# A change to a kernel

A Trainium2 kernel in raw Bass. Each change is traced through the code before it is run; then its result is given, and at the end why.

## The inputs

From the reference program:

~~~python
kernel_name = 'mk_macaron_d1_jaxref_r8_f735e7'
_drawn_inputs = setup_inputs
def setup_inputs(seed: int=0):
    np.random.seed(seed)
    _w = jnp.asarray
    def _L0_attn_setup():
        import jax, jax.numpy as jnp
        import numpy as np
        D_MODEL = 128
        N_HEADS = 16
        D_HEAD = D_MODEL // N_HEADS
        EPS = 1e-06
        B, N = (1, 256)
        def _phi(x):
            return jax.nn.elu(x) + 1.0
        def _split_heads(y, b, n):
            return y.reshape(b, n, N_HEADS, D_HEAD).transpose(0, 2, 1, 3)
        key = jax.random.key(seed)
        ks = jax.random.split(key, 10)
        s = 1.0 / np.sqrt(D_MODEL)
        return {'x': jax.random.normal(ks[0], (B, N, D_MODEL), dtype=jnp.float32), 'mask': jnp.tril(jnp.ones((N, N), dtype=bool)), 'Wq': jax.random.normal(ks[1], (D_MODEL, D_MODEL), dtype=jnp.float32) * s, 'bq': jax.random.normal(ks[2], (D_MODEL,), dtype=jnp.float32) * s, 'Wk': jax.random.normal(ks[3], (D_MODEL, D_MODEL), dtype=jnp.float32) * s, 'bk': jax.random.normal(ks[4], (D_MODEL,), dtype=jnp.float32) * s, 'Wv': jax.random.normal(ks[5], (D_MODEL, D_MODEL), dtype=jnp.float32) * s, 'bv': jax.random.normal(ks[6], (D_MODEL,), dtype=jnp.float32) * s, 'Wo': jax.random.normal(ks[7], (D_MODEL, D_MODEL), dtype=jnp.float32) * s, 'bo': jax.random.normal(ks[8], (D_MODEL,), dtype=jnp.float32) * s}
    _L0_attn_in = _L0_attn_setup()
    def _L0_ffn_setup():
        import jax, jax.numpy as jnp
        import numpy as np
        NUM_EXPERTS = 8
        TOP_K = 2
        B, S, D, DF = (4, 256, 128, 512)
        key = jax.random.key(seed)
        ks = jax.random.split(key, 5)
        scale_in = 1.0 / np.sqrt(D)
        scale_ff = 1.0 / np.sqrt(DF)
        return {'x': jax.random.normal(ks[0], (B, S, D), dtype=jnp.float32), 'Wg': jax.random.normal(ks[1], (D, NUM_EXPERTS), dtype=jnp.float32) * scale_in, 'W1': jax.random.normal(ks[2], (NUM_EXPERTS, D, DF), dtype=jnp.float32) * scale_in, 'b1': jnp.zeros((NUM_EXPERTS, DF), dtype=jnp.float32), 'W2': jax.random.normal(ks[3], (NUM_EXPERTS, DF, D), dtype=jnp.float32) * scale_ff, 'b2': jnp.zeros((NUM_EXPERTS, D), dtype=jnp.float32)}
    _L0_ffn_in = _L0_ffn_setup()
    _d = {'L0_attn_x': _L0_attn_in['x'], 'L0_attn_mask': _L0_attn_in['mask'], 'L0_attn_Wq': _L0_attn_in['Wq'], 'L0_attn_bq': _L0_attn_in['bq'], 'L0_attn_Wk': _L0_attn_in['Wk'], 'L0_attn_bk': _L0_attn_in['bk'], 'L0_attn_Wv': _L0_attn_in['Wv'], 'L0_attn_bv': _L0_attn_in['bv'], 'L0_attn_Wo': _L0_attn_in['Wo'], 'L0_attn_bo': _L0_attn_in['bo'], 'L0_ffn_Wg': _L0_ffn_in['Wg'], 'L0_ffn_W1': _L0_ffn_in['W1'], 'L0_ffn_b1': _L0_ffn_in['b1'], 'L0_ffn_W2': _L0_ffn_in['W2'], 'L0_ffn_b2': _L0_ffn_in['b2']}
    _x0 = _d['L0_attn_x']
    _d['L0_attn_x'] = jax.random.normal(jax.random.fold_in(jax.random.key(seed), 1), (1, 2048, 128), dtype=_x0.dtype)
    del _x0
    return _d
def setup_inputs(seed=0):
    import zlib
    import numpy as np
    out = dict(_drawn_inputs(seed))
    spreads = {'L0_ffn_b1': (0.0, 0.1), 'L0_ffn_b2': (0.0, 0.1)}
    factors = {'L0_attn_bq': 22.089, 'L0_attn_bk': 26.072, 'L0_attn_Wq': 3.116}
    for name, (base, spread) in spreads.items():
        noise = np.random.default_rng([zlib.crc32(name.encode()), seed]).standard_normal(out[name].shape)
        drawn = base * np.exp(spread * noise) if base else spread * noise
        out[name] = jnp.asarray(drawn.astype(out[name].dtype))
    for name, factor in factors.items():
        out[name] = (out[name] * factor).astype(out[name].dtype)
    return out
~~~

## The kernel

This version passes the check below. Parts that the changes do not touch are left out, as marked.

~~~python
from contextlib import ExitStack
import concourse.bass as bass
from concourse import mybir
F32 = mybir.dt.float32
F32R = mybir.dt.float32r
BF16 = mybir.dt.bfloat16
I32 = mybir.dt.int32
U32 = mybir.dt.uint32
ALU = mybir.AluOpType
ACT = mybir.ActivationFunctionType
AX = mybir.AxisListType
P = 128
RING = 3
def at_least(eng, sem, value):
    if isinstance(value, int) and value <= 0:
        return
    eng.wait_ge(sem, value)
def macaron_kernel(nc, x_d, Wq, bq, Wk, bk, Wv, bv, Wo, bo, Wg, W1b, W2, b2, out_d):
    T, D = x_d.shape[1], x_d.shape[2]
    E, DF = W2.shape[0], W2.shape[1]
    H, DH = 16, D // 16
    NT = T // P
    FC = DF // P
    TOPK = 2
    NS = (TOPK * T + E * (P - 1)) // P
    QD = 3 * D
    VE = DH + 1
    PAD = 2 * TOPK * T
    LN_EPS, ATT_EPS = 1e-5, 1e-6
    CH = 4
    NC = NT // CH
    HOTS = ((0, 8), (8, 16), (16, 20))
    ACT_Q, POOL_Q = 20, 30
    assert D == P and NS % RING == 0 and T & (T - 1) == 0
    with ExitStack() as ctx:
        def sb(name, shape, dt=F32):
            return ctx.enter_context(nc.sbuf_tensor(name, shape, dt))
        def sem(name):
            return ctx.enter_context(nc.semaphore(name))
        banks = ctx.enter_context(nc.psum_tensor("banks", [P, 8, 512], F32))
# ... lines 41 to 45 left out
        before = sb("before", [P, E, E])
        head_mask = sb("head_mask", [P, VE, H])
# ... lines 48 to 139 left out
        qk = sb("qk", [P, 2, 2 * P])
        vx = sb("vx", [P, 2, VE, H])
        qT = sb("qT", [P, 2, P])
        kv = sb("kv", [P, 2, DH, P])
        state = sb("state", [P, H * VE])
# ... lines 145 to 151 left out
        xn_rows = [nc.dram_tensor(f"xn_rows{f}", [T, D], F32).ap() for f in range(2)]
        y_rows = [nc.dram_tensor(f"y_rows{f}", [TOPK * T, D], F32).ap() for f in range(2)]
# ... lines 154 to 178 left out
        xa_sb, xa_ps, xaT_sb, qkv_ps = map(sem, ("xa_sb", "xa_ps", "xaT_sb", "qkv_ps"))
        neg_sb, exp_sb, over_sb, v_sb, phi_sb = map(sem, ("neg_sb", "exp_sb", "over_sb", "v_sb", "phi_sb"))
        qT_ps, qT_sb, kv_sb, prefix_ps = map(sem, ("qT_ps", "qT_sb", "kv_sb", "prefix_ps"))
        state_ps, state_sb = map(sem, ("state_ps", "state_sb"))
# ... lines 183 to 186 left out
        def y_bank(r): return banks[:, 5 + r, 0:P]
        def h_bank(r): return banks[:, 2 + r, :]
        w_allT_bank = banks[:, 1, 0:P]
        def xnT_bank(c): return banks[:, 2 + c, :]
        GATE_A = (NT // 2, NT - CH)
        def logit_bank(f, late): return banks[:, 0, 0:NT * E] if late else (banks[:, 4, QD:QD + NT * E] if f else banks[:, 6, 0:NT * E])
        before_bank = banks[:, 7, 0:NT * E]
        count_bank = banks[:, 1, 0:E]
# ... lines 195 to 197 left out
        xa_bank, qT_bank, xn_bank = banks[:, 5, 0:P], banks[:, 5, P:2 * P], banks[:, 5, 2 * P:3 * P]
        def xn_tail_bank(t): return banks[:, (1, 2, 3, 5)[t % 4], 0:P]
        inter_bank = banks[:, 3, 0:H * VE]
        proj_bank, m_bank = banks[:, 6, 0:P], banks[:, 6, P:2 * P]
        state_bank = banks[:, 7, 0:H * VE]
        def slots(eng, body):
            for r in range(RING):
                body(r, r)
            with eng.Fori(1, NS // RING - 1) as j:
                for r in range(RING):
                    body(j * RING + r, r)
            for r in range(RING):
                body(NS - RING + r, r)
        def tokens(eng, body):
            for i in range(2):
                body(i, i)
            with eng.Fori(1, NT // 2 - 1) as j:
                for r in range(2):
                    body(j * 2 + r, r)
            for i in (NT - 2, NT - 1):
                body(i, i % 2)
# ... lines 219 to 251 left out
                def stage(i, r):
                    e = sp.value_load(expert_i[0:1, bass.ds(i, 1)], min_val=0, max_val=E - 1)
                    at_least(sp, h_ps, base + i - RING + 1)
                    at_least(sp, h_biased, base + i - RING + 1)
                    sp.dma_start(w1b[:, r, :], W1b[bass.ds(e, 1), :, :].rearrange("a p n -> (a p) n")).then_inc(w1b_in[r], 16)
# ... lines 257 to 270 left out
        def _(pool):
# ... lines 272 to 275 left out
            g.memset(before[:, :, :], 1.0).then_inc(const_step, 1)
            g.memset(head_mask[:, :, :], 1.0).then_inc(const_step, 1)
            pool.wait_ge(const_step, 5)
            g.affine_select(out=ident[:, :], in_=ident[:, :], compare_op=ALU.not_equal, fill=1.0, base=0,
# ... lines 280 to 296 left out
            pool.wait_ge(const_step, 6)
            g.affine_select(out=head_mask[:, :, :], in_=head_mask[:, :, :], compare_op=ALU.is_ge, fill=0.0,
                            base=DH - 1, pattern=[[0, VE], [DH, H]], channel_multiplier=-1).then_inc(consts, 1)
            g.memset(tile_mask[:, :], 1.0).then_inc(const_step, 1)
# ... lines 301 to 311 left out
            pool.wait_ge(const_step, 14)
            g.memset(vx[:, :, :, :], 1.0).then_inc(consts, 1)
            g.memset(state[:, :], 0.0).then_inc(consts, 1)
            pool.wait_ge(b2_in, 16 * NT)
            g.tensor_tensor(b2_blk[:, :, :], b2_rep[:, :].unsqueeze(1).to_broadcast([P, NT, P]),
                            tile_mask[:, :].unsqueeze(2).to_broadcast([P, NT, P]), ALU.mult).then_inc(b2_blk_ready, 1)
            def ffn_moves(f):
                pool.wait_ge(hi_ready, f + 1)
                KT = TOPK * NT
                g.tensor_tensor(hi_val[:, :, 1, :], hi_hot[:, :, :],
                                pair_no[:, :].unsqueeze(2).to_broadcast([P, KT, NS]), ALU.mult).then_inc(pair_ready, 1)
                for q in range(POOL_Q, KT):
                    g.tensor_scalar(lo_hot[:, q, :], lane_no[:, :], lo_f[:, q:q + 1], None,
                                    ALU.is_equal).then_inc(pair_ready, 1)
                pool.wait_ge(xn_stored, 16 * (NC + NT * f))
                pool.wait_ge(table_ready, f + 1)
                lag = 7
                for n in range(NS + lag):
                    if n < NS:
                        at_least(pool, xg_ps, NS * f + n - RING + 1)
                        g.indirect_dma_start(
                            out=xg[:, n % RING, :], out_offset=None, in_=xn_rows[f][:, :],
                            in_offset=bass.IndirectOffsetOnAxis(ap=src_row[:, n:n + 1], axis=0),
                        ).then_inc(gathered[n % RING], 16)
                    i = n - lag
                    if i >= 0:
                        pool.wait_ge(y_sb, NS * f + i + 1)
                        g.indirect_dma_start(
                            out=y_rows[f][:, :],
                            out_offset=bass.IndirectOffsetOnAxis(ap=dst_row[:, i:i + 1], axis=0),
                            in_=y_tile[:, i % RING, :], in_offset=None,
                            bounds_check=TOPK * T - 1, oob_is_err=False,
                        ).then_inc(scattered[i % RING], 16)
            def reciprocal_root(k, a, b):
                pool.wait_ge(att_var, k + 1)
                g.tensor_tensor(rstd[:, a:b], var[:, a:b], minus_half[:, a:b], ALU.pow).then_inc(att_rstd, 1)
            def add_first(f):
                for t in range(0, NT, 2):
                    if t % CH == 0:
                        pool.wait_ge(b2_added, NC * f + t // CH + 1)
                    pool.wait_ge(y0_weighted, NT * f + t + 2)
                    g.tensor_tensor(y_back[:, 0, t:t + 2, :], y_back[:, 0, t:t + 2, :], x[:, t:t + 2, :],
                                    ALU.add).then_inc(x_first, 1)
                    if f == 0 and t == 2 * CH:
                        reciprocal_root(0, 0, CH)
            ffn_moves(0)
            add_first(0)
            def phi(i, r):
                pool.wait_ge(exp_sb, i + 1)
                pool.wait_ge(over_sb, i + 1)
                at_least(pool, local_sb, i - 1)
                at_least(pool, kv_sb, i - 1)
                at_least(pool, state_ps, i - 1)
                g.tensor_tensor(qk[:, r, :], over[:, r, :], expo[:, r, :], ALU.add).then_inc(phi_sb, 1)
            def outer(i, r):
                phi(i, r)
                pool.wait_ge(phi_sb, i + 1)
                pool.wait_ge(v_sb, i + 1)
                at_least(pool, prefix_ps, i - 1)
                k4 = qk[:, r, P:2 * P].rearrange("p (h d) -> p h d", h=H).unsqueeze(1).to_broadcast([P, DH, H, DH])
                v4 = vx[:, r, 0:DH, :].unsqueeze(3).to_broadcast([P, DH, H, DH])
                o4 = kv[:, r, :, :].rearrange("p e (h d) -> p e h d", h=H)
                g.tensor_tensor(o4, k4, v4, ALU.mult).then_inc(kv_sb, 1)
            def ln3_moments(j):
                pool.wait_ge(stats_ready, j * 2 + (NT + 2))
# ... lines 377 to 379 left out
                pool.wait_ge(ln3_step, j * 7 + 2)
                g.tensor_tensor(halves[:, :, :], halves[:, :, :], scales[:, :, :], ALU.mult).then_inc(ln3_step, 1)
                g.tensor_tensor(quarter_apart[:, :], apart[:, :], quarter[:, :], ALU.mult).then_inc(ln3_step, 1)
                pool.wait_ge(ln3_step, j * 7 + 4)
                g.tensor_tensor(apart[:, :], apart[:, :], quarter_apart[:, :], ALU.mult).then_inc(ln3_step, 1)
                g.tensor_tensor(var_2[:, :], halves[:, :, 1], eps_2[:, :], ALU.add).then_inc(ln3_step, 1)
                pool.wait_ge(ln3_step, j * 7 + 6)
# ... lines 387 to 389 left out
                pool.wait_ge(ln3_root, j + 1)
                g.tensor_tensor(shift_3[:, cols], halves[:, :, 0], rstd_3[:, cols], ALU.mult).then_inc(ln3_ready, 1)
            outer(0, 0)
            reciprocal_root(1, CH, NT)
# ... lines 394 to 405 left out
        def _(act):
            s = nc.scalar
            def ffn(f):
# ... lines 409 to 431 left out
                def rows(i, r):
                    act.wait_ge(xg_ps, base + i + 1)
                    at_least(act, h_ps, base + i - RING + 1)
                    s.copy(xgT[:, r, :], xg_bank).then_inc(xg_sb, 1)
                def step(i, r, lead=True):
                    if lead:
                        rows(i + 2, (r + 2) % RING)
                    act.wait_ge(h_biased, base + i + 1)
                    at_least(act, y_ps, base + i - RING + 1)
                    s.activation(h_act[:, r, :], h_pre[:, r, :], ACT.Gelu_apprx_tanh).then_inc(h_gelu, 1)
# ... lines 442 to 448 left out
                for r in range(RING):
                    step(NS - RING + r, r, lead=(r + 2 < RING))
                if f == 0:
                    s.activation(warm[:, :], gap[:, 0:1], ACT.Exp)
                act.wait_ge(w_allT_ps, f + 1)
                s.copy(w_allT[:, :], w_allT_bank).then_inc(w_allT_sb, 1)
                for t in range(NT):
                    if t % CH == 0:
                        act.wait_ge(y_loaded[t // CH], 16 * TOPK * (f + 1))
                    s.activation(y_back[:, 0, t, :], y_back[:, 0, t, :], ACT.Copy,
                                 scale=half_w[:, 0, t:t + 1]).then_inc(y0_weighted, 1)
            ffn(0)
            def norm_3(j, r):
                t = 2 * j + r
                act.wait_ge(ln3_ready, j + 1)
                if not (isinstance(j, int) and j == 0):
                    act.wait_ge(xnT_ps, t + (NC - 1))
                    act.wait_ge(xn_stored, t * 16 + 16 * (NC - 1))
                s.activation(xn_ring[:, r, :], x[:, bass.ds(t, 1), :].rearrange("p a d -> p (a d)"), ACT.Identity,
                             bias=shift_3[:, bass.ds(t, 1)], scale=rstd_3[:, bass.ds(t, 1)]).then_inc(xn_ready, 1)
            def turned_3(j, r, bank):
                act.wait_ge(xnT_ps, 2 * j + r + (NC + 1))
                s.copy(xnT[:, r * P:(r + 1) * P], bank).then_inc(xnT_sb, 1)
            def norm(i, r):
                if isinstance(i, int) and i == CH:
                    act.wait_ge(shift_ready, 2)
                at_least(act, xa_ps, i - 1)
                s.activation(xa[:, r, :], x[:, bass.ds(i, 1), :].rearrange("p a d -> p (a d)"), ACT.Identity,
                             bias=shift[:, bass.ds(i, 1)], scale=rstd[:, bass.ds(i, 1)]).then_inc(xa_sb, 1)
            def pre(i, r, gate=None):
                act.wait_ge(xa_ps, i + 1)
                if gate is not None:
                    turned_3(gate, r, xn_bank)
                at_least(act, qkv_ps, i - 1)
                s.copy(xaT[:, r, :], xa_bank).then_inc(xaT_sb, 1)
                act.wait_ge(qkv_ps, i + 1)
                at_least(act, exp_sb, i - 1)
                s.activation(neg[:, r, :], qkv_bank[:, 0:2 * P], ACT.Relu, scale=-1.0).then_inc(neg_sb, 1)
                at_least(act, kv_sb, i - 1)
                at_least(act, state_ps, i - 1)
                s.copy(vx[:, r, 0:DH, :], qkv_bank[:, 2 * P:QD].rearrange("p (h d) -> p d h", h=H)).then_inc(v_sb, 1)
                at_least(act, phi_sb, i - 1)
                s.activation(over[:, r, :], qkv_bank[:, 0:2 * P], ACT.Relu).then_inc(over_sb, 1)
                act.wait_ge(neg_sb, i + 1)
                s.activation(expo[:, r, :], neg[:, r, :], ACT.Exp, scale=-1.0).then_inc(exp_sb, 1)
            def post(i, r):
                act.wait_ge(m_ps, i + 1)
                at_least(act, proj_ps, i - 1)
                s.copy(mT[:, r, :], m_bank).then_inc(mT_sb, 1)
            act.wait_ge(consts, 14)
            act.wait_ge(shift_ready, 1)
            norm(0, 0)
            norm(1, 1)
            pre(0, 0)
            pre(1, 1)
            norm(2, 0)
            def attn(j, r, lead=True, last_norm=False):
                i = 2 * j + r
                known = isinstance(j, int)
                act.wait_ge(qT_ps, i + 1)
                at_least(act, inter_ps, i - 1)
                s.copy(qT[:, r, :], qT_bank).then_inc(qT_sb, 1)
                gate = None if known and j < 2 else j - 2
                if gate is not None:
                    norm_3(gate, r)
                if not (known and i == 0):
                    post(i - 1, 1 - r)
                if lead:
                    pre(i + 2, r, gate)
                else:
                    turned_3(gate, r, xn_bank)
                if not (known and i + 3 >= NT):
                    norm(i + 3, 1 - r)
            for j in range(2):
                for r in range(2):
                    attn(j, r)
            with act.Fori(2, NT // 2 - 2) as j:
                for r in range(2):
                    attn(j, r)
            for i in range(NT - 4, NT):
                attn(i // 2, i % 2, lead=(i < NT - 2))
            for r in range(2):
                norm_3(NT // 2 - 2, r)
            for r in range(2):
                turned_3(NT // 2 - 2, r, xn_tail_bank(r))
            post(NT - 1, (NT - 1) % 2)
            for r in range(2):
                norm_3(NT // 2 - 1, r)
            for r in range(2):
                turned_3(NT // 2 - 1, r, xn_tail_bank(2 + r))
            ffn(1)
        @block.vector
        def _(dve):
            v = nc.vector
            steps = [0]
            def link(ins):
                steps[0] += 1
                ins.then_inc(dve_step, 1)
                dve.wait_ge(dve_step, steps[0])
            def variance(a, b, done):
                me, mo = stats[:, a:b, 1], stats[:, a:b, 4]
                v.tensor_tensor(m_sum[:, a:b], me, mo, ALU.add).then_inc(dve_step, 1)
                v.tensor_tensor(v_sum[:, a:b], stats[:, a:b, 2], stats[:, a:b, 5], ALU.add).then_inc(dve_step, 1)
                steps[0] += 2
                link(v.tensor_tensor(m_dif[:, a:b], me, mo, ALU.subtract))
                v.tensor_scalar(mean[:, a:b], m_sum[:, a:b], 0.5, None, ALU.mult).then_inc(dve_step, 1)
                steps[0] += 1
                link(v.scalar_tensor_tensor(out=v_dif[:, a:b], in0=m_dif[:, a:b], scalar=0.25, in1=m_dif[:, a:b],
                                            op0=ALU.mult, op1=ALU.mult))
                link(v.scalar_tensor_tensor(out=v_dif[:, a:b], in0=v_sum[:, a:b], scalar=1.0 / D, in1=v_dif[:, a:b],
                                            op0=ALU.mult, op1=ALU.add))
                v.tensor_scalar(var[:, a:b], v_dif[:, a:b], LN_EPS, None, ALU.add).then_inc(done, 1)
            def attention_shift(k, a, b):
                dve.wait_ge(att_rstd, k + 1)
                v.scalar_tensor_tensor(out=shift[:, a:b], in0=mean[:, a:b], scalar=-1.0, in1=rstd[:, a:b],
                                       op0=ALU.mult, op1=ALU.mult).then_inc(shift_ready, 1)
            def gate_and_route(f):
                if f == 0:
                    dve.wait_ge(consts, 14)
                for late, (a, b) in enumerate(((0, GATE_A[f]), (GATE_A[f], NT))):
# ... lines 569 to 580 left out
                    link(v.tensor_reduce(rank[:, a:b, :], beats[:, a:b, :, :], AX.X, ALU.add))
                v.tensor_scalar(chosen[:, :, :], rank[:, :, :], float(TOPK), None, ALU.is_lt).then_inc(chosen_ready, 1)
                v.tensor_scalar(is_rank[:, 0, :, :], rank[:, :, :], 0.0, None, ALU.is_equal).then_inc(dve_step, 1)
                steps[0] += 1
                link(v.tensor_scalar(is_rank[:, 1, :, :], rank[:, :, :], 1.0, None, ALU.is_equal))
                dve.wait_ge(counts_ps, f + 1)
                link(v.tensor_copy(tiles_of[:, :], count_bank))
# ... lines 588 to 590 left out
                link(v.tensor_tensor(below[:, :, :], before[:, :, :],
                                     tiles_of[:, :].unsqueeze(1).to_broadcast([P, E, E]), ALU.mult))
                link(v.tensor_reduce(first_tile[:, :], below[:, :, :], AX.X, ALU.add))
                v.tensor_tensor(end_tile[:, :], first_tile[:, :], tiles_of[:, :], ALU.add).then_inc(dve_step, 1)
                steps[0] += 1
                link(v.tensor_scalar(first_tile[:, :], first_tile[:, :], float(P), None, ALU.mult))
                link(v.tensor_tensor(slot[:, :, :], before_bank.rearrange("p (t e) -> p t e", e=E),
                                     first_tile[:, :].unsqueeze(1).to_broadcast([P, NT, E]), ALU.add))
                link(v.tensor_tensor(picked[:, :, :, :], is_rank[:, :, :, :],
                                     slot[:, :, :].unsqueeze(1).to_broadcast([P, TOPK, NT, E]), ALU.mult))
                with nc.allow_low_precision(reason="whole numbers below 2 ** 24, summed in float32"):
                    link(v.tensor_reduce(pos_i[:, :], picked[:, :, :, :].rearrange("p k t e -> p (k t) e"),
                                         AX.X, ALU.add))
                v.tensor_scalar(hi_i[:, :], pos_i[:, :], 7, None, ALU.logical_shift_right).then_inc(dve_step, 1)
                steps[0] += 1
                link(v.tensor_scalar(lo_i[:, :], pos_i[:, :], P - 1, None, ALU.bitwise_and))
                v.tensor_copy(hi_f[:, :], hi_i[:, :]).then_inc(dve_step, 1)
                steps[0] += 1
# ... lines 609 to 611 left out
                KT = TOPK * NT
                v.tensor_tensor(hi_hot[:, :, :], slot_no[:, :].unsqueeze(1).to_broadcast([P, KT, NS]),
                                hi_f[:, :].unsqueeze(2).to_broadcast([P, KT, NS]), ALU.is_equal).then_inc(hi_ready, 1)
                dve.wait_ge(hi_ready, f + 1)
                v.tensor_scalar(hi_val[:, :, 0, :], hi_hot[:, :, :], own_lane[:, 0:1], None,
                                ALU.mult).then_inc(hot_ready, 1)
                for a, b in HOTS:
                    v.tensor_tensor(lo_hot[:, a:b, :], lane_no[:, :].unsqueeze(1).to_broadcast([P, b - a, P]),
                                    lo_f[:, a:b].unsqueeze(2).to_broadcast([P, b - a, P]),
                                    ALU.is_equal).then_inc(hot_ready, 1)
                both = logit[:, :, :].unsqueeze(1).to_broadcast([P, TOPK, NT, E])
                link(v.tensor_tensor(picked[:, :, :, :], is_rank[:, :, :, :], both, ALU.mult))
                link(v.tensor_reduce(top[:, :, :], picked[:, :, :, :], AX.X, ALU.add))
                v.tensor_tensor(gap[:, :], top[:, 1, :], top[:, 0, :], ALU.subtract).then_inc(gap_ready, 1)
                link(v.tensor_tensor(past[:, :, :], slot_no[:, :].unsqueeze(2).to_broadcast([P, NS, E]),
                                     end_tile[:, :].unsqueeze(1).to_broadcast([P, NS, E]), ALU.is_ge))
                link(v.tensor_reduce(expert_f[:, :], past[:, :, :], AX.X, ALU.add))
                v.tensor_scalar(expert_w[:, :], expert_f[:, :], float(E - 1), float(DF), ALU.min, ALU.mult).then_inc(dve_step, 1)
                steps[0] += 1
                v.tensor_scalar(expert_i[:, :], expert_f[:, :], float(E - 1), None, ALU.min).then_inc(experts_ready, 1)
                dve.wait_ge(back_ps, f + 1)
                link(v.tensor_copy(back[:, :], back_bank))
                v.tensor_scalar(empty[:, :], back[:, NS:2 * NS], 0.0, float(PAD), ALU.is_equal, ALU.mult).then_inc(dve_step, 1)
                steps[0] += 1
                link(v.scalar_tensor_tensor(out=row_f[:, :], in0=back[:, NS:2 * NS], scalar=float(P), in1=back[:, 0:NS],
                                            op0=ALU.mult, op1=ALU.add))
                link(v.scalar_tensor_tensor(out=dst_row[:, :], in0=row_f[:, :], scalar=-float(P), in1=empty[:, :],
                                            op0=ALU.add, op1=ALU.add))
                v.tensor_scalar(src_row[:, :], dst_row[:, :], T - 1, None, ALU.bitwise_and).then_inc(table_ready, 1)
                dve.wait_ge(gap_exp_ready, f + 1)
                link(v.tensor_scalar(gap_den[:, :], gap_exp[:, :], 1.0, 2.0, ALU.add, ALU.mult))
                link(v.reciprocal(half_w[:, 0, :], gap_den[:, :]))
                link(v.tensor_tensor(half_w[:, 1, :], half_w[:, 0, :], gap_exp[:, :], ALU.mult))
                link(v.tensor_tensor(w_pair[:, :, :, :], is_rank[:, :, :, :],
                                     half_w[:, :, :].unsqueeze(3).to_broadcast([P, TOPK, NT, E]), ALU.mult))
                v.tensor_tensor(w_all[:, :, :], w_pair[:, 0, :, :], w_pair[:, 1, :, :], ALU.add).then_inc(w_all_ready, 1)
            def experts(f):
                base = NS * f
                def hidden(i, r):
                    dve.wait_ge(h_ps, base + i + 1)
                    at_least(dve, h_gelu, base + i - RING + 1)
                    v.tensor_tensor(h_pre[:, r, :].rearrange("p (c n) -> p c n", c=FC),
                                    h_bank(r).rearrange("p (c n) -> p c n", c=FC),
                                    w1b[:, r, DF:DF + FC].unsqueeze(2).to_broadcast([P, FC, P]),
                                    ALU.add).then_inc(h_biased, 1)
                def output(j, r):
                    i = j * RING + r
                    dve.wait_ge(y_ps, base + i + 1)
                    at_least(dve, scattered[r], j * 16 + 16 * (NS // RING) * f)
                    v.tensor_copy(y_tile[:, r, :], y_bank(r)).then_inc(y_sb, 1)
                LAG = 2
# ... lines 663 to 666 left out
                with dve.Fori(1, NS // RING) as j:
                    for r in range(RING):
                        hidden(j * RING + r, r)
                        output(j if r >= LAG else j - 1, (r - LAG) % RING)
                output(NS // RING - 1, RING - 2)
                output(NS // RING - 1, RING - 1)
            def combine(f):
# ... lines 674 to 677 left out
                for t in range(NT):
                    dve.wait_ge(x_first, (NT * f + t) // 2 + 1)
                    v.scalar_tensor_tensor(out=x[:, t, :], in0=y_back[:, 1, t, :],
                                           scalar=half_w[:, 1, t:t + 1], in1=y_back[:, 0, t, :],
                                           op0=ALU.mult, op1=ALU.add).then_inc(x_final if f else x_mid, 1)
                    if f == 0 and t:
                        dve.wait_ge(x_mid, t)
                        v.bn_stats(stats[:, t - 1, :], x[:, t - 1, :]).then_inc(stats_ready, 1)
                        if t == CH:
                            dve.wait_ge(stats_ready, CH)
                            variance(0, CH, att_var)
                    if f == 0 and t == 2 * CH + 2:
                        attention_shift(0, 0, CH)
                if f == 0:
# ... lines 692 to 695 left out
            def start_half(half):
# ... lines 697 to 706 left out
                for t in range(a, b):
                    v.tensor_scalar(xn[:, t, :], x[:, t, :], mean[:, t:t + 1], rstd[:, t:t + 1],
                                    ALU.subtract, ALU.mult).then_inc(xn_ready, 1)
            start_half(0)
            start_half(1)
            gate_and_route(0)
            dve.wait_ge(attn_in, 16 * 12)
            v.tensor_scalar(row_0[:, :], own_lane[0:2, :], 0.0, None, ALU.is_equal).then_inc(dve_step, 1)
            steps[0] += 1
            link(v.tensor_copy(bias_hi[:, :], bias[:, :]))
            link(v.tensor_tensor(bias_lo[:, :], bias[:, :], bias_hi[:, :].bitcast(F32), ALU.subtract))
            link(v.tensor_scalar(bias_lo[:, :], bias_lo[:, :], own_lane[0:2, 0:1], None, ALU.mult))
            v.scalar_tensor_tensor(out=bias_2[:, :], in0=bias_hi[:, :].bitcast(F32), scalar=row_0[:, 0:1],
                                   in1=bias_lo[:, :], op0=ALU.mult, op1=ALU.add).then_inc(bias_split, 1)
            experts(0)
            combine(0)
            def attend(i, r):
                first = isinstance(i, int) and i == 0
                dve.wait_ge(prefix_ps, i + 1)
                at_least(dve, local_sb, i)
                q4 = qk[:, r, 0:P].unsqueeze(1).unsqueeze(1).to_broadcast([P, 3, VE // 3, P])
                v.tensor_tensor(prod[:, :].rearrange("p (b e n) -> p b e n", b=3, n=P),
                                prefix_bank.rearrange("p b (e n) -> p b e n", n=P), q4, ALU.mult).then_inc(prod_sb, 1)
                dve.wait_ge(prod_sb, i + 1)
                at_least(dve, nd_sb, i)
                v.tensor_reduce(local[:, :, :].rearrange("p e h -> p (e h)"),
                                prod[:, :].rearrange("p (g d) -> p g d", d=DH), AX.X, ALU.add).then_inc(local_sb, 1)
                dve.wait_ge(state_ps, i + 1)
                v.tensor_tensor(state[:, :], state_bank, head_mask[:, :, :].rearrange("p e h -> p (e h)"),
                                ALU.mult).then_inc(state_sb, 1)
                dve.wait_ge(local_sb, i + 1)
                dve.wait_ge(inter_ps, i + 1)
                v.tensor_tensor(nd[:, :, :].rearrange("p e h -> p (e h)"), inter_bank,
                                local[:, :, :].rearrange("p e h -> p (e h)"), ALU.add).then_inc(nd_sb, 1)
                if not first:
                    residual(i - 1)
                dve.wait_ge(nd_sb, i + 1)
                v.tensor_scalar(den[:, :], nd[:, DH, :], ATT_EPS, None, ALU.add).then_inc(den_sb, 1)
                dve.wait_ge(den_sb, i + 1)
                v.reciprocal(rden[:, :], den[:, :]).then_inc(rden_sb, 1)
                if not first:
                    moments(i - 1)
                dve.wait_ge(rden_sb, i + 1)
                at_least(dve, m_ps, i - 1)
                v.tensor_tensor(merged[:, r, :].rearrange("p (h d) -> p d h", h=H), nd[:, 0:DH, :],
                                rden[:, :].unsqueeze(1).to_broadcast([P, DH, H]), ALU.mult).then_inc(merged_sb, 1)
            def residual(i):
                dve.wait_ge(proj_ps, i + 1)
                xt = x[:, bass.ds(i, 1), :].rearrange("p a d -> p (a d)")
                v.tensor_tensor(xt, proj_bank, xt, ALU.add).then_inc(x_attn, 1)
            def moments(i):
                dve.wait_ge(x_attn, i + 1)
                v.bn_stats(stats[:, bass.ds(i, 1), :].rearrange("p a d -> p (a d)"),
                           x[:, bass.ds(i, 1), :].rearrange("p a d -> p (a d)")).then_inc(stats_ready, 1)
            attention_shift(1, CH, NT)
            for i in range(2):
                attend(i, i)
            with dve.Fori(1, NT // 2) as j:
                for r in range(2):
                    attend(2 * j + r, r)
            residual(NT - 1)
            moments(NT - 1)
            gate_and_route(1)
            experts(1)
            combine(1)
        @block.tensor
        def _(pe):
            mm = nc.tensor.matmul
            pe.wait_ge(consts, 14)
            def gate():
                def turn(c):
                    for t in range(c * CH, (c + 1) * CH):
                        pe.wait_ge(xn_ready, t + 1)
                        last = pe.transpose(xnT_bank(c)[:, (t % CH) * P:(t % CH + 1) * P], xn[:, t, :], ident[:, :])
                    last.then_inc(xnT_ps, 1)
                def logits(c):
                    pe.wait_ge(xnT_sb, c + 1)
                    bank = logit_bank(0, c * CH >= GATE_A[0])
                    for t in range(c * CH, (c + 1) * CH):
                        last = mm(bank[:, t * E:(t + 1) * E], xnT[:, t * P:(t + 1) * P], wg[:, :], start=True, stop=True)
                    if (c + 1) * CH in (GATE_A[0], NT):
                        last.then_inc(logits_ps, 1)
# ... lines 789 to 799 left out
            def route(f):
                pe.wait_ge(chosen_ready, f + 1)
                for t in range(NT):
                    mm(count_bank, ones_bf[:, :], chosen[:, t, :], start=(t == 0), stop=(t == NT - 1))
                for t in range(NT - 1):
                    left = NT - 1 - t
                    mm(before_bank[:, (t + 1) * E:], ones_bf[:, :],
                       chosen[:, t, :].unsqueeze(1).to_broadcast([P, left, E]), start=(t == 0),
                       stop=False, skip_group_check=True)
                last = mm(before_bank, strict_bf[:, :], chosen[:, :, :].rearrange("p t e -> p (t e)"),
                          start=False, stop=True, skip_group_check=True)
                last.then_inc(counts_ps, 1)
                KT = TOPK * NT
                pe.wait_ge(pair_ready, (KT - POOL_Q + 1) * f + 1)
                for q in range(KT):
# ... lines 815 to 819 left out
                    if q >= POOL_Q:
                        pe.wait_ge(pair_ready, (KT - POOL_Q + 1) * f + 1 + q - POOL_Q + 1)
                    last = mm(back_bank, lo_hot[:, q, :], hi_val[:, q, :, :].rearrange("p a s -> p (a s)"),
                              start=(q == 0), stop=(q == KT - 1))
                last.then_inc(back_ps, 1)
            def experts(f):
# ... lines 826 to 829 left out
                def hidden(j, r, ahead):
                    i = j * RING + r + ahead
                    q = (r + ahead) % RING
                    fills = j + (r + ahead) // RING + 1
                    pe.wait_ge(w1b_in[q], fills * 16 + 16 * (NS // RING) * f)
                    pe.wait_ge(xg_sb, base + i + 1)
                    at_least(pe, h_biased, base + i - RING + 1)
                    for c in range(FC):
                        last = mm(h_bank(q)[:, c * P:(c + 1) * P], w1b[:, q, c * P:(c + 1) * P], xgT[:, q, :],
                                  start=True, stop=True)
                    last.then_inc(h_ps, 1)
                def output(i, r):
                    col = pe.value_load(expert_w[0:1, bass.ds(i, 1)], min_val=0, max_val=(E - 1) * DF)
                    pe.wait_ge(h_gelu, base + i + 1)
                    at_least(pe, y_sb, base + i - RING + 1)
                    for c in range(FC):
                        last = mm(y_bank(r), h_act[:, r, c * P:(c + 1) * P], w2[:, bass.ds(col + c * P, P)],
                                  start=(c == 0), stop=(c == FC - 1))
                    last.then_inc(y_ps, 1)
                def transposed_rows(j, r, ahead):
                    slot_r = (r + ahead) % RING
                    fills = j + (r + ahead) // RING + 1
                    pe.wait_ge(gathered[slot_r], fills * 16 + 16 * (NS // RING) * f)
                    at_least(pe, xg_sb, base + j * RING + r + ahead)
                    pe.transpose(xg_bank, xg[:, slot_r, :], ident[:, :]).then_inc(xg_ps, 1)
                def step(j, r, last=False):
                    i = j * RING + r
                    if not (last and r + 2 >= RING):
                        transposed_rows(j, r, 2)
                    if not (last and r + 1 >= RING):
                        hidden(j, r, 1)
                    if not (isinstance(i, int) and i == 0):
                        output(i - 1, (r - 1) % RING)
                transposed_rows(0, 0, 0)
# ... lines 864 to 870 left out
                for r in range(RING):
                    step(NS // RING - 1, r, last=True)
                output(NS - 1, (NS - 1) % RING)
                if f == 0:
                    pe.wait_ge(b2_blk_ready, 1)
                pe.wait_ge(w_all_ready, f + 1)
                pe.transpose(w_allT_bank, w_all[:, :, :].rearrange("p t e -> p (t e)"), ident[:, :]).then_inc(w_allT_ps, 1)
                pe.wait_ge(w_allT_sb, f + 1)
                pe.wait_ge(y_sb, NS * (f + 1))
                for c in range(NC):
                    last = mm(banks[:, 2 + c, :], w_allT[:, :],
                              b2_blk[:, c * CH:(c + 1) * CH, :].rearrange("p t n -> p (t n)"), start=True, stop=True)
                    last.then_inc(b2_ps, 1)
            gate()
            route(0)
            experts(0)
            wqkv = w_attn[:, 0:3, :].rearrange("p k n -> p (k n)")
            def turn_3(j, r, bank):
                pe.wait_ge(xn_ready, 2 * j + r + (NT + 1))
                pe.transpose(bank, xn_ring[:, r, :], ident[:, :]).then_inc(xnT_ps, 1)
            def gate_3(j, r, late=False, done=False):
                t = 2 * j + r
                pe.wait_ge(xnT_sb, t + (NC + 1))
                last = mm(logit_bank(1, late)[:, bass.ds(t * E, E)], xnT[:, r * P:(r + 1) * P], wg[:, :],
                          start=True, stop=True)
                if done:
                    last.then_inc(logits_ps, 1)
            def turn_x(i, r, gate=None):
                pe.wait_ge(xa_sb, i + 1)
                at_least(pe, xaT_sb, i)
                at_least(pe, qT_sb, i - 1)
                if gate is not None:
                    turn_3(gate, r, xn_bank)
                pe.transpose(xa_bank, xa[:, r, :], ident[:, :]).then_inc(xa_ps, 1)
            def project(i, r, gate=None):
                at_least(pe, over_sb, i)
                if gate is not None:
                    gate_3(gate, r)
                mm(qkv_bank, ones2[:, :], bias_2[:, 0:QD], start=True, stop=False)
                pe.wait_ge(xaT_sb, i + 1)
                mm(qkv_bank, xaT[:, r, :], wqkv, start=False, stop=True).then_inc(qkv_ps, 1)
            def turn_m(i, r):
                pe.wait_ge(merged_sb, i + 1)
                at_least(pe, x_attn, i)
                pe.transpose(m_bank, merged[:, r, :], ident[:, :]).then_inc(m_ps, 1)
            def out_proj(i, r):
                pe.wait_ge(mT_sb, i + 1)
                mm(proj_bank, ones2[:, :], bias_2[:, QD:], start=True, stop=False)
                mm(proj_bank, mT[:, r, :], w_attn[:, 3, :], start=False, stop=True).then_inc(proj_ps, 1)
            def attn(j, r, lead=True):
                i = 2 * j + r
                first = isinstance(i, int) and i == 0
                gate = None if isinstance(j, int) and j < 2 else j - 2
                pe.wait_ge(phi_sb, i + 1)
                pe.wait_ge(xaT_sb, i + 2 if lead else NT)
                pe.transpose(qT_bank, qk[:, r, 0:P], ident[:, :]).then_inc(qT_ps, 1)
                pe.wait_ge(kv_sb, i + 1)
                at_least(pe, prod_sb, i)
                n = VE // 3
                for b in range(2):
                    mm(prefix_bank[:, b, :], tri[:, :], kv[:, r, b * n:(b + 1) * n, :].rearrange("p e n -> p (e n)"),
                       start=True, stop=True)
                mm(prefix_bank[:, 2, 0:2 * P], tri[:, :], kv[:, r, 2 * n:, :].rearrange("p e n -> p (e n)"),
                   start=True, stop=True)
                mm(prefix_bank[:, 2, 2 * P:], tri[:, :], qk[:, r, P:2 * P], start=True, stop=True).then_inc(prefix_ps, 1)
                if not first:
                    turn_m(i - 1, 1 - r)
                if lead:
                    turn_x(i + 2, r, gate)
                pe.wait_ge(qT_sb, i + 1)
                if not first:
                    pe.wait_ge(state_sb, i)
                at_least(pe, nd_sb, i)
                mm(inter_bank, qT[:, r, :], state[:, :], start=True, stop=True).then_inc(inter_ps, 1)
                mm(state_bank, qk[:, r, P:2 * P], vx[:, r, :, :].rearrange("p e h -> p (e h)"),
                   start=first, stop=True, skip_group_check=True).then_inc(state_ps, 1)
                if not first:
                    out_proj(i - 1, 1 - r)
                if lead:
                    project(i + 2, r, gate)
                else:
                    turn_3(gate, r, xn_bank)
                    pe.wait_ge(over_sb, NT)
                    gate_3(gate, r, done=(i == GATE_A[1] + 3))
            pe.wait_ge(bias_split, 1)
            for i in range(2):
                turn_x(i, i)
                project(i, i)
            for j in range(2):
                for r in range(2):
                    attn(j, r)
            with pe.Fori(2, NT // 2 - 1) as j:
                for r in range(2):
                    attn(j, r)
            for r in range(2):
                attn(NT // 2 - 1, r, lead=False)
            pe.wait_ge(prod_sb, NT)
            turn_3(NT // 2 - 2, 0, xn_tail_bank(0))
            turn_3(NT // 2 - 2, 1, xn_tail_bank(1))
            turn_m(NT - 1, (NT - 1) % 2)
            out_proj(NT - 1, (NT - 1) % 2)
            for r in range(2):
                gate_3(NT // 2 - 2, r, late=True)
            for r in range(2):
                turn_3(NT // 2 - 1, r, xn_tail_bank(2 + r))
            for r in range(2):
                gate_3(NT // 2 - 1, r, late=True, done=(r == 1))
            route(1)
            experts(1)
_INS = ['L0_attn_x', 'L0_attn_Wq', 'L0_attn_bq', 'L0_attn_Wk', 'L0_attn_bk', 'L0_attn_Wv', 'L0_attn_bv',
        'L0_attn_Wo', 'L0_attn_bo', 'L0_ffn_Wg', 'W1b', 'L0_ffn_W2', 'L0_ffn_b2']
def kernel(**inputs):
# ... lines 983 to 988 left out
    E, D, DF = W1.shape
    inputs['W1b'] = _np.concatenate([W1, b1.reshape(E, DF // P, P).transpose(0, 2, 1)], axis=2)
    arrays, args = {}, []
    for name in _INS:
        a = _np.ascontiguousarray(inputs[name])
        arrays[f"in_{name}"] = a
        args.append(nc.dram_tensor(f"in_{name}", a.shape, _mybir.dt.from_np(a.dtype), kind="ExternalInput").ap())
    shape = inputs['L0_attn_x'].shape
    out = nc.dram_tensor("out_0", shape, _mybir.dt.float32, kind="ExternalOutput").ap()
# ... lines 998 to 1001 left out
~~~

## The check

Each version is built for the chip and then run in the instruction-level simulator with its race detector on. The run must end, and the outputs must be finite and agree with the reference within bounds. A version can fail by a data race, a semaphore race, a deadlock, NaN or inf, wrong values, a read of memory that it has not written, or a refusal by the build. The simulator fills memory that was never written with NaN and refuses most reads of bytes that still belong to an earlier tile.

## Change 1, to the kernel above

~~~diff
--- before.py
+++ after.py
@@ -476,11 +476,15 @@
                 s.activation(xa[:, r, :], x[:, bass.ds(i, 1), :].rearrange("p a d -> p (a d)"), ACT.Identity,
                              bias=shift[:, bass.ds(i, 1)], scale=rstd[:, bass.ds(i, 1)]).then_inc(xa_sb, 1)
             def pre(i, r, gate=None):
+                copy_x(i, r, gate)
+                exponentials(i, r)
+            def copy_x(i, r, gate=None):
                 act.wait_ge(xa_ps, i + 1)
                 if gate is not None:
                     turned_3(gate, r, xn_bank)
                 at_least(act, qkv_ps, i - 1)
                 s.copy(xaT[:, r, :], xa_bank).then_inc(xaT_sb, 1)
+            def exponentials(i, r):
                 act.wait_ge(qkv_ps, i + 1)
                 at_least(act, exp_sb, i - 1)
                 s.activation(neg[:, r, :], qkv_bank[:, 0:2 * P], ACT.Relu, scale=-1.0).then_inc(neg_sb, 1)
@@ -505,20 +509,24 @@
             def attn(j, r, lead=True, last_norm=False):
                 i = 2 * j + r
                 known = isinstance(j, int)
+                gate = None if known and j < 2 else j - 2
                 act.wait_ge(qT_ps, i + 1)
+                if lead:
+                    act.wait_ge(xa_ps, i + 3)
                 at_least(act, inter_ps, i - 1)
                 s.copy(qT[:, r, :], qT_bank).then_inc(qT_sb, 1)
-                gate = None if known and j < 2 else j - 2
-                if gate is not None:
-                    norm_3(gate, r)
+                if lead:
+                    copy_x(i + 2, r, gate)
                 if not (known and i == 0):
                     post(i - 1, 1 - r)
                 if lead:
-                    pre(i + 2, r, gate)
+                    exponentials(i + 2, r)
                 else:
                     turned_3(gate, r, xn_bank)
                 if not (known and i + 3 >= NT):
                     norm(i + 3, 1 - r)
+                if not (known and i < 3):
+                    norm_3(j - 2 + r, 1 - r)
             for j in range(2):
                 for r in range(2):
                     attn(j, r)
@@ -527,8 +535,7 @@
                     attn(j, r)
             for i in range(NT - 4, NT):
                 attn(i // 2, i % 2, lead=(i < NT - 2))
-            for r in range(2):
-                norm_3(NT // 2 - 2, r)
+            norm_3(NT // 2 - 2, 1)
             for r in range(2):
                 turned_3(NT // 2 - 2, r, xn_tail_bank(r))
             post(NT - 1, (NT - 1) % 2)
@@ -731,9 +738,6 @@
                 at_least(dve, nd_sb, i)
                 v.tensor_reduce(local[:, :, :].rearrange("p e h -> p (e h)"),
                                 prod[:, :].rearrange("p (g d) -> p g d", d=DH), AX.X, ALU.add).then_inc(local_sb, 1)
-                dve.wait_ge(state_ps, i + 1)
-                v.tensor_tensor(state[:, :], state_bank, head_mask[:, :, :].rearrange("p e h -> p (e h)"),
-                                ALU.mult).then_inc(state_sb, 1)
                 dve.wait_ge(local_sb, i + 1)
                 dve.wait_ge(inter_ps, i + 1)
                 v.tensor_tensor(nd[:, :, :].rearrange("p e h -> p (e h)"), inter_bank,
@@ -742,6 +746,9 @@
                     residual(i - 1)
                 dve.wait_ge(nd_sb, i + 1)
                 v.tensor_scalar(den[:, :], nd[:, DH, :], ATT_EPS, None, ALU.add).then_inc(den_sb, 1)
+                dve.wait_ge(state_ps, i + 1)
+                v.tensor_tensor(state[:, :], state_bank, head_mask[:, :, :].rearrange("p e h -> p (e h)"),
+                                ALU.mult).then_inc(state_sb, 1)
                 dve.wait_ge(den_sb, i + 1)
                 v.reciprocal(rden[:, :], den[:, :]).then_inc(rden_sb, 1)
                 if not first:
@@ -895,12 +902,9 @@
                           start=True, stop=True)
                 if done:
                     last.then_inc(logits_ps, 1)
-            def turn_x(i, r, gate=None):
+            def turn_x(i, r):
                 pe.wait_ge(xa_sb, i + 1)
                 at_least(pe, xaT_sb, i)
-                at_least(pe, qT_sb, i - 1)
-                if gate is not None:
-                    turn_3(gate, r, xn_bank)
                 pe.transpose(xa_bank, xa[:, r, :], ident[:, :]).then_inc(xa_ps, 1)
             def project(i, r, gate=None):
                 at_least(pe, over_sb, i)
@@ -923,7 +927,12 @@
                 gate = None if isinstance(j, int) and j < 2 else j - 2
                 pe.wait_ge(phi_sb, i + 1)
                 pe.wait_ge(xaT_sb, i + 2 if lead else NT)
+                at_least(pe, qT_sb, i)
                 pe.transpose(qT_bank, qk[:, r, 0:P], ident[:, :]).then_inc(qT_ps, 1)
+                if lead:
+                    if gate is not None:
+                        turn_3(gate, r, xn_bank)
+                    turn_x(i + 2, r)
                 pe.wait_ge(kv_sb, i + 1)
                 at_least(pe, prod_sb, i)
                 n = VE // 3
@@ -935,20 +944,18 @@
                 mm(prefix_bank[:, 2, 2 * P:], tri[:, :], qk[:, r, P:2 * P], start=True, stop=True).then_inc(prefix_ps, 1)
                 if not first:
                     turn_m(i - 1, 1 - r)
-                if lead:
-                    turn_x(i + 2, r, gate)
                 pe.wait_ge(qT_sb, i + 1)
                 if not first:
                     pe.wait_ge(state_sb, i)
                 at_least(pe, nd_sb, i)
                 mm(inter_bank, qT[:, r, :], state[:, :], start=True, stop=True).then_inc(inter_ps, 1)
-                mm(state_bank, qk[:, r, P:2 * P], vx[:, r, :, :].rearrange("p e h -> p (e h)"),
-                   start=first, stop=True, skip_group_check=True).then_inc(state_ps, 1)
                 if not first:
                     out_proj(i - 1, 1 - r)
                 if lead:
                     project(i + 2, r, gate)
-                else:
+                mm(state_bank, qk[:, r, P:2 * P], vx[:, r, :, :].rearrange("p e h -> p (e h)"),
+                   start=first, stop=True, skip_group_check=True).then_inc(state_ps, 1)
+                if not lead:
                     turn_3(gate, r, xn_bank)
                     pe.wait_ge(over_sb, NT)
                     gate_3(gate, r, done=(i == GATE_A[1] + 3))
~~~

### Trace

1. The hunks in order.
 - ACT `pre` is split into `copy_x` (bank 5 reads, `xnT`, `xaT`) and `exponentials` (bank 4 reads).
 - ACT `attn` also waits `xa_ps` >= i+3 before the `qT` copy, runs `copy_x(i+2)` before `post`, and moves `norm_3` to the end as `norm_3(j - 2 + r, 1 - r)`.
 - The ACT tail keeps one explicit `norm_3(NT // 2 - 2, 1)`.
 - DVE `attend` moves the `state` product from before `nd` to after `den`.
 - PE `turn_x` loses its `qT_sb` wait and the `turn_3` call.
 - PE `attn` adds `at_least(pe, qT_sb, i)` and moves `turn_3` and `turn_x(i + 2)` up to just after the `qT` transpose.
 - PE issues the state matmul after `project`.

2. Constants. T = 2048, so NT = 16, NC = 4, CH = 4. The ACT `Fori` covers i = 4..11 and its tail 12..15; the PE `Fori` covers i = 4..13.

3. New `norm_3` indices. Token t = 2(j-2+r) + (1-r) = i-3, and ring slot 1-r is the parity of t. i = 3 gives t = 0 and i = 4 gives t = 1. i = 11 gives 8, and 12..15 give 9..12. The explicit call gives 13 and the kept final pair gives 14 and 15. Every token appears once, in order.

4. Does the `norm_3` at i = 3 lose a needed wait? It has integer j = 0, so it skips `act.wait_ge(xnT_ps, t + (NC - 1))` and the `xn_stored` wait. Those protect the previous occupant of an `xn_ring` slot, and t = 0 is the first `norm_3` write there. The declaration of `xn_ring` is left out, so an alias cannot be checked. No printed line uses that name earlier. At t = 1 the waits are 4 and 64, met by the first half's four turns and four stores. At t = 2 (i = 5) `xnT_ps` >= 5 is token 0's turn in PE iteration 4. Nothing printed is exposed.

5. Is `xn_ready` met for PE `turn_3`? In PE iteration i it turns t = i-4 and waits for 16 + i-3. That norm is the end of ACT iteration i-1. i = 4 needs 17, supplied at ACT i = 3; i = 15 needs 28, supplied at ACT i = 14. The tail's t = 12 and 13 come from ACT i = 15 and the explicit call.

6. Can ACT stall for ever on `ln3_ready`? At odd i = 3 it needs pair 0, hence `moments(1)` in `attend(2)`. That needs `state_ps` 3, from PE iteration 2, which follows `project(4)`. `project(4)` needs `xaT_sb` 5, from ACT iteration 2, and `over_sb` 4, from ACT iteration 1. Both precede the stall. Pool's placement of `ln3_moments` is left out. In the passing code ACT waited for pair 0 in iteration 4 before `pre(6)`, so pool cannot have put it behind outer(6). Outer(5) needs the exponentials of 5, which ACT issues before the i = 3 `norm_3`. It also needs `state_ps` 4 and `prefix_ps` 4, from PE iteration 3, whose `qT_sb` 4, `mT_sb` 3 and `xaT_sb` 6 precede the stall as well. The same shift holds at i = 9, and the last pairs need no later exponentials. No cycle.

7. Bank 5 holds `xa_bank`, `qT_bank` and `xn_bank`. Do PE writes meet ACT reads there? The Trainium skill on PSUM makes a TensorE write and a ScalarE read of one bank and quadrant a collision even at disjoint columns. In a lead iteration PE writes qT, xn, then xa. ACT reads none of them before `act.wait_ge(xa_ps, i + 3)`, which counts turn i+2, the last of the three. The skill's TensorE page states that matmuls complete in program order, so all three have landed. ACT then reads qT, xn and xa. PE's next write, the qT of i+1, waits `xaT_sb` >= i+3, counted by the last of those reads, and ScalarE is strict FIFO. For i = 0: PE waits `xaT_sb` 2, ACT waits `xa_ps` 3, and PE i = 1 waits `xaT_sb` 3. In the prologue `turn_x(1)` waits `xaT_sb` 1. Ordered both ways.

8. Bank 5 without lead. At i = 14 PE waits `xaT_sb` 16, covering ACT's reads of i = 13. It transposes qT, waits `qT_sb` 15, then turns t = 10, and `gate_3` waits for that copy. At i = 15 the qT write follows it. The tail turns use banks 1, 2, 3 and 5; `prod_sb` NT precedes the first ones. Clear.

9. `xaT` and `xnT` slots. `copy_x(i+2)` waits `qkv_ps` >= i+1, so `project(i)` has read its slot. `turned_3` for t = i-4 overwrites what `gate_3(i-6)` read in PE iteration i-2, ahead of the awaited `xa_ps`. `norm(i+3)` waits `xa_ps` i+2, freeing its `xa` slot.

10. Bank 4. `project(i+2)` first waits `over_sb` >= i+2, whose increment is ACT's last read of `qkv_bank` for i+1; `gate_3` writes that bank after the same wait. It needs `xnT_sb`, which `copy_x` supplies before ACT blocks on `qkv_ps` i+3. That order matters: PE reaches `project` past `out_proj(i-1)`, which needs `mT_sb` i from `post(i-1)`, also before `exponentials`. Deadlock question closed.

11. State matmul after `project`. Does anything overwrite its operands? `vx` is rewritten by `exponentials(i+2)` behind `state_ps` >= i+1, and `qk` by pool `phi(i+2)` behind the same value. PE issues the matmul with no further wait after `project`, so ACT, blocked there, is released. The bank 7 read by DVE at i-1 is covered by `pe.wait_ge(state_sb, i)`, still ahead of it.

12. Moved DVE product. It writes `state` after `state_ps` i+1; the `inter` matmul that reads the old `state` precedes the state matmul on PE. `nd` now waits only for `inter_ps`. `residual(i-1)` before it needs `proj_ps` i from `out_proj(i-1)`, which on PE precedes the state matmul and needs only `post(i-1)` and `merged(i-1)`, the end of the previous `attend`. `den` is still awaited through `den_sb` before `reciprocal`. Operands are unchanged, so legality is too.

13. Accumulation. `start=first` on `state_bank` still applies only to i = 0, and no printed line writes bank 7 between state updates. Values are arithmetically those of the passing kernel.

14. Weighing. No fault was found. The riskiest access is PE's `turn_x(i + 2)` into bank 5 before ACT has copied qT; `act.wait_ge(xa_ps, i + 3)` with `pe.wait_ge(xaT_sb, i + 2 if lead else NT)` closes it. The residual doubt is pool's hidden loop and the `xn_ring` declaration. The forecast is a pass.

Verdict before the run: it passes the check (chance of passing: 90 in 100).

### Result

The version passed the check.

## Why change 1 passed

A near version deadlocked:

~~~text
DeadlockException: Deadlock detected!
simulate(): machine quiescent with 40 timeline(s) still parked — deadlock:
  core 0 I-1522: parked on SemWait { wait: SyncWait { sync_type: semaphore, id: 172, ant_name: Some("xa_ps"), wait_mode: sem_ge_imm, wait_value: Some(3), wait_reg: None }, receive_overhead_ns: 8 }
  core 0 I-2320: parked on SemWait { wait: SyncWait { sync_type: semaphore, id: 183, ant_name: Some("prefix_ps"), wait_mode: sem_ge_imm, wait_value: Some(1), wait_reg: None }, receive_overhead_ns: 7 }
[cut]
~~~

From that version to this one:

~~~diff
--- before.py
+++ after.py
@@ -906,5 +906,4 @@
                 pe.wait_ge(xa_sb, i + 1)
                 at_least(pe, xaT_sb, i)
-                at_least(pe, qT_sb, i - 1)
                 pe.transpose(xa_bank, xa[:, r, :], ident[:, :]).then_inc(xa_ps, 1)
             def project(i, r, gate=None):
@@ -929,4 +928,5 @@
                 pe.wait_ge(phi_sb, i + 1)
                 pe.wait_ge(xaT_sb, i + 2 if lead else NT)
+                at_least(pe, qT_sb, i)
                 pe.transpose(qT_bank, qk[:, r, 0:P], ident[:, :]).then_inc(qT_ps, 1)
                 if lead:
~~~

The easiest break is the new ACT–PE handshake over bank 5, which holds `xa_bank`, `qT_bank` and `xn_bank`. ACT's `attn` now waits `act.wait_ge(xa_ps, i + 3)` before copying qT, so PE's `turn_x(i + 2)` must not depend on that copy.

The near version kept `at_least(pe, qT_sb, i - 1)` inside `turn_x`. Called with i + 2, it asks `qT_sb` >= i + 1, which only the waiting ACT copy can supply. At i = 0, PE needs `qT_sb` 1 and ACT needs `xa_ps` 3. The message shows I-1522 parked on `xa_ps` 3 and I-2320 on `prefix_ps` 1, since PE's prefix matmuls come after `turn_x`. PE's own entry is cut, so its `qT_sb` wait is likely, not printed. In the kernel before the change that wait was harmless, because ACT copied qT before asking for `xa_ps` i + 3.

Here the wait is `at_least(pe, qT_sb, i)` ahead of the qT transpose, so it asks for the previous copy, whose `xa_ps` wait needs only the previous `turn_x`. In the lead iterations bank 5 stays exclusive: ACT reads after the iteration's last PE write, and PE's next write waits `xaT_sb`, ACT's last read. The cycle rule comes from the code; the bank rule from the Trainium skill's PSUM page. The simulator pass shows nothing about a chip run.

The trace in hindsight. Step 7 decided it, with step 14 naming the line: bank 5 is handed over by `xa_ps` and `xaT_sb` in both directions. The trace never said why `qT_sb` had to leave `turn_x`; keeping it there closes a cycle at i = 0.

Step 12 is false in "`nd` now waits only for `inter_ps`": `dve.wait_ge(local_sb, i + 1)` stands too. It is also false in "needs only `post(i-1)` and `merged(i-1)`": PE first passes waits on `kv_sb`, `prod_sb`, `qT_sb`, `state_sb` and `nd_sb`, and `turn_m` on `x_attn`.

Steps 4 and 6 rested on left-out lines: the `xn_ring` declaration and pool's `ln3_moments` loop. The run settles both doubts for the simulator.

To carry over. When a wait for a later transpose is moved ahead of a copy on one engine, check that the transpose's own engine does not still wait for that copy, counting with the argument actually passed (here i + 2).
